# A change to a kernel

A Trainium2 kernel in Tile. Each change is traced through the code before it is run; then its result is given, and at the end why.

## The inputs

From the reference program:

~~~python
kernel_name = 'mk_gps_d1_gnn_r16_e137e6'
~~~

The reference program's inputs, by name, type and shape:

~~~text
x: float32 [625, 512]
src: int32 [10625]
dst: int32 [10625]
edge_attr_512: float32 [10625, 512]
L0_gnn_path_coeffs: float32 [64]
L0_gnn_path_indices: int32 [64, 3]
L0_mix_W_qkv: float32 [512, 1536]
L0_mix_random_matrix: float32 [64, 32]
L0_mix_W_out: float32 [512, 512]
L0_mix_b_out: float32 [512]
L0_ffn_Wr: float32 [512, 64]
L0_ffn_sWg: float32 [2, 512, 512]
L0_ffn_sWu: float32 [2, 512, 512]
L0_ffn_sWd: float32 [2, 512, 512]
L0_ffn_Wg: float32 [64, 512, 512]
L0_ffn_Wu: float32 [64, 512, 512]
L0_ffn_Wd: float32 [64, 512, 512]
~~~

## The kernel

This version passes the check below. Parts that the changes do not touch are left out, as marked.

~~~python
from contextlib import ExitStack
import concourse.bass as bass
import concourse.tile as tile
from concourse import mybir
from concourse.masks import make_identity
from concourse._compat import with_exitstack
F32 = mybir.dt.float32
F32R = mybir.dt.float32r
BF16 = mybir.dt.bfloat16
I32 = mybir.dt.int32
AF = mybir.ActivationFunctionType
ALU = mybir.AluOpType
AX = mybir.AxisListType
PSUM = bass.MemoryType.PSUM
DRAM = bass.MemoryType.DRAM
DVE, SPE = mybir.EngineType.DVE, mybir.EngineType.SP
N, D, E = 625, 512, 10625
TN, NT = 125, 5
TE, NTE = 125, 85
NPATH, NSEG, U = 64, 16, 32
WT = 2
NW = (NTE + 1) // WT
T = 8
GROUPS = [(0, 5)] + [(t, T) for t in range(5, NTE, T)]
NG = len(GROUPS)
AHEAD_P = 2
# ... lines 27 to 33 stand in the diff
CLASSES = ((15, 125), (27, 96), (54, 64), (64, 32))
EPS = 1e-5
def slots_of(place):
    return next(c for p, c in CLASSES if place < p)
def windows(g):
    return [(0,), (1, 2), (3, 4)] if g == 0 else [(j, j + 1) for j in range(0, T, WT)]
def window_of(g):
    return (GROUPS[g][0] + 1) // WT
def node_tiles(g):
    t0, nt = GROUPS[g]
    lo = int(N * TE * t0 / E) - 20
    hi = int(N * TE * (t0 + nt) / E) + 20
    return [q for q in range(NT) if lo < (q + 1) * TN and hi >= q * TN]
@with_exitstack
def tile_gps(ctx: ExitStack, tc: tile.TileContext, x, src, dst, ea, pc, pi, wqkv, rmat, wout, bout,
             wr, swg, swu, swd, wg, wu, wd, out, dbg=None):
    nc = tc.nc
    const = ctx.enter_context(tc.tile_pool(name="const", bufs=1))
# ... lines 52 to 57 stand in the diff
    psR = pre.enter_context(tc.tile_pool(name="psR", bufs=2, space=PSUM))
    psT = pre.enter_context(tc.tile_pool(name="psT", bufs=4, space=PSUM))
    psA = pre.enter_context(tc.tile_pool(name="psA", bufs=2, space=PSUM))
    attc = ExitStack()
# ... lines 62 to 67 stand in the diff
    xn_d = dram.tile([N, D], F32, name="xn_d")
    hx_d = dram.tile([N, D + NX], F32, name="hx_d")
    eps = const.tile([128, 1], F32, name="eps")
    nc.vector.memset(eps, EPS)
    warm = const.tile([128, 1], F32, name="warm")
    nc.scalar.activation(warm, eps, AF.Sqrt)
    ei = gnn.tile([NTE, 2, TE], I32, tag="st_t", name="ei", bufs=2)
    for k, s in enumerate((src, dst)):
        nc.scalar.dma_start(ei[:, k, :], s.rearrange("(t p) -> t p", p=TE))
    xb = xpool.tile([TN, NT, D], F32, name="xb")
# ... lines 78 to 80 left out
    pint = xpool.tile([1, 3 * NPATH], I32, name="pint")
    ident = const.tile([128, 128], F32, name="ident")
    make_identity(nc, ident)
    iot = const.tile([128, 128], F32, name="iot")
    nc.gpsimd.iota(iot, pattern=[[1, 128]], base=0, channel_multiplier=0, allow_small_or_imprecise_dtypes=True)
    row_i = const.tile([128, 1], I32, name="row_i")
# ... lines 87 to 93 stand in the diff
        nc.gpsimd.memset(lohi[:, 1, t0:t0 + nt], float((qs[-1] + 1) * TN))
    ef = gnn.tile([NTE, 2, TE], F32, tag="ot_t", name="ef", bufs=1)
    nc.vector.tensor_copy(ef, ei)
    t = tp([TE, 2, NTE])
    for k in range(2):
        nc.tensor.transpose(t[:, k, :], ef[:, k, :], ident[:NTE, :NTE])
    srcT = xpool.tile([TE, NTE], I32, name="srcT")
    nc.vector.tensor_copy(srcT, t[:, 0, :])
    dstT = xpool.tile([TE, NTE], F32, name="dstT")
    nc.vector.tensor_copy(dstT, t[:, 1, :])
    tb = tp([128, NW])
    nc.tensor.matmul(tb[:, 0:1], ones[0:1, :], dstT[0:1, 0:1], start=True, stop=True)
    nc.tensor.matmul(tb[:, 1:NW], ones[0:1, :], dstT[0:1, 1:NTE:WT], start=True, stop=True)
    ea_t, x1_t = {}, {}
    def load_ea(g):
        t0, nt = GROUPS[g]
        a = ring.tile([128, T, D], F32, tag="ring", name="ea_t")
        ea_t[g] = a
        nc.sync.dma_start(a[:TE, 0:nt, :], ea[t0 * TE:(t0 + nt) * TE, :].rearrange("(t p) d -> p t d", p=TE))
    def load_x1(g, rows=None):
        t0, nt = GROUPS[g]
        b = ring.tile([128, T, D], F32, tag="ring", name="x1_t")
        x1_t[g] = b
        for i in range(nt):
            nc.gpsimd.indirect_dma_start(out=b[:TE, i, :], out_offset=None, in_=xn_d if rows is None else rows,
# ... lines 119 to 122 left out
    base = xpool.tile([128, NW], F32, name="base")
    nc.vector.tensor_copy(base, tb)
    relf = xpool.tile([TE, NTE], F32, name="rel")
    nc.vector.tensor_tensor(relf[:, 0:1], dstT[:, 0:1], base[:TE, 0:1], op=ALU.subtract)
    nc.vector.tensor_tensor(relf[:, 1:].rearrange("p (w r) -> p w r", r=WT),
                            dstT[:, 1:].rearrange("p (w r) -> p w r", r=WT),
                            base[:TE, 1:].unsqueeze(2).to_broadcast([TE, NW - 1, WT]), op=ALU.subtract)
    bad, bad2 = lohi[:, 2, :], lohi[:, 3, :]
    nc.vector.tensor_tensor(bad, dstT, lohi[:, 0, :], op=ALU.is_lt)
    nc.vector.tensor_tensor(bad2, dstT, lohi[:, 1, :], op=ALU.is_ge)
    nc.vector.tensor_tensor(bad, bad, bad2, op=ALU.add)
    nc.vector.scalar_tensor_tensor(bad, relf, 0.0, bad, op0=ALU.is_lt, op1=ALU.add)
    nc.vector.scalar_tensor_tensor(bad, relf, float(U), bad, op0=ALU.is_ge, op1=ALU.add)
    nbad = xpool.tile([TE, 1], F32, name="nbad")
    nc.vector.tensor_reduce(nbad, bad, axis=AX.X, op=ALU.add)
    t = tp([128, 1])
    nc.tensor.matmul(t, ones[:TE, :], nbad, start=True, stop=True)
    slow = const.tile([128, 1], F32, name="slow")
    nc.vector.tensor_single_scalar(slow, t, 0.0, op=ALU.is_gt)
    slow_i = xpool.tile([1, 1], I32, name="slow_i")
    nc.vector.tensor_copy(slow_i, slow[0:1, :])
    mv = const.tile([TN, NT, 2], F32, name="mv")
    rs = const.tile([TN, NT], F32, name="rs")
    def stats(q):
        st = work.tile([TN, 6], F32, name="st")
# ... lines 148 to 150 left out
    def normed(dst_ap, q):
        nc.vector.reciprocal(rs[:, q:q + 1], rs[:, q:q + 1])
        nc.vector.tensor_scalar(dst_ap, xb[:, q, :], mv[:, q, 0:1], rs[:, q:q + 1], op0=ALU.subtract, op1=ALU.mult)
    xn_all = ring.tile([128, T, D], F32, tag="ring", name="xn_all")
# ... lines 155 to 162 left out
    off = xpool.tile([1, 3 * NPATH], I32, name="off")
    nc.vector.tensor_single_scalar(off, pint, 5, op=ALU.logical_shift_left)
    n0 = GROUPS[0][1]
    mv0 = const.tile([TE, n0, 2], F32, name="mv0")
    rs0 = const.tile([TE, n0, 2], F32, name="rs0")
    def norm_rows(i):
        nc.vector.reciprocal(rs0[:, i, 0:1], rs0[:, i, 0:1])
        nc.vector.scalar_tensor_tensor(rs0[:, i, 1:2], mv0[:, i, 0:1], -1.0, rs0[:, i, 0:1], op0=ALU.mult,
                                       op1=ALU.mult)
        nc.scalar.activation(x1_t[0][:TE, i, :], x1_t[0][:TE, i, :], AF.Identity, bias=rs0[:, i, 1:2],
                             scale=rs0[:, i, 0:1])
    for i in range(n0):
        st = work.tile([TN, 6], F32, name="st")
        nc.vector.bn_stats(st, x1_t[0][:TE, i, :])
        nc.vector.bn_aggr(mv0[:, i, :], st)
        nc.scalar.activation(rs0[:, i, 0:1], mv0[:, i, 1:2], AF.Sqrt, bias=eps[:TE, :])
# ... lines 179 to 181 left out
    def path_regs(b):
        _, regs = nc.values_load_multi_w_load_instructions(
            off[0:1, 3 * PB * b:3 * PB * (b + 1)], engines=[DVE], min_val=0, max_val=480,
            skip_runtime_bounds_check_because="path indices name one of 16 segments")
        return regs
    pcol = xpool.tile([128, 3], I32, name="pcol")
# ... lines 188 to 194 stand in the diff
        for h in range(2):
            nc.sync.dma_start(pcol[h * 64:(h + 1) * 64, :], pi)
            nc.sync.dma_start(ccol[h * 64:(h + 1) * 64, :], pc.rearrange("(p o) -> p o", o=1))
            nc.sync.dma_start(rr[h * 64:(h + 1) * 64, h * 32:(h + 1) * 32], rmat)
        nc.sync.dma_start(bo, bout.rearrange("(o d) -> o d", o=1).to_broadcast([TN, D]))
        nc.sync.dma_start(wr_s, wr.rearrange("(k p) e -> p k e", p=128))
    row = const.tile([128, 1], F32, name="row")
# ... lines 202 to 213 stand in the diff
        nc.vector.tensor_single_scalar(r32_i[:, 0:1], row_i, 31, op=ALU.bitwise_and)
        nc.vector.tensor_single_scalar(r32_i[:, 1:2], row_i, 5, op=ALU.arith_shift_right)
        nc.vector.tensor_copy(r32, r32_i)
        nc.vector.tensor_scalar(blk4, iot[:, 0:4], r32[:, 1:2], None, op0=ALU.is_equal)
    def constants_2():
        for g in range(NG):
            nw = len(windows(g))
            tmp = work.tile([128, 4], F32, name="tmp4")
            nc.vector.tensor_tensor(tmp[:, :nw], base[:, window_of(g):window_of(g) + nw], blk4[:, :nw], op=ALU.mult)
            nc.vector.tensor_reduce(nodeid[:, g:g + 1], tmp[:, :nw], axis=AX.X, op=ALU.add)
        nc.vector.tensor_scalar(nodeid, nodeid, r32[:, 0:1], None, op0=ALU.add)
        pf = const.tile([128, 3], F32, name="pf")
        nc.vector.tensor_copy(pf, pcol)
        nc.vector.memset(wps, 0.0)
        for h in range(2):
            s = slice(h * 64, (h + 1) * 64)
            nc.vector.tensor_scalar(wps[s, :, h], iot[s, 0:NSEG], pf[s, 2:3], ccol[s, :], op0=ALU.is_equal,
                                    op1=ALU.mult)
        nc.vector.tensor_scalar(tri, iot[:TN, 0:TN], row[:TN, :], None, op0=ALU.is_gt)
# ... lines 233 to 240 stand in the diff
    gover = keep.tile([TN, NT, NX], F32, name="gover")
    idx = keep.tile([128, NX], I32, name="idx")
    eid = keep.tile([1, NX], I32, name="eid")
# ... lines 244 to 250 stand in the diff
            skip_runtime_bounds_check_because="a permutation of the experts")
        for i in ins:
            tc.keep_in_program_order(i)
        return vs[0]
    def of_expert(s, r, v):
        if v is None:
            return s[r].rearrange("(k p) f -> p k f", p=128)
        return s.rearrange("e (k p) f -> p e k f", p=128)[:, bass.ds(v, 1)].rearrange("p o k f -> p (o k) f")
    pairs, thirds, ids = {}, {}, {}
    def load_pair(r):
        ids[r] = expert_id(r, SPE) if r >= NSTAT else None
        w = ring.tile([128, 2, 4, D], F32, tag="ring", name="wgu")
        for i, s in enumerate((wg, wu)):
# ... lines 264 to 272 stand in the diff
    def load_shared(e):
        wsh[e] = []
        for i, s in enumerate((swg, swu, swd)):
            w = wpools["S"].tile([128, 4, D], F32, tag=f"ws{i}", name=f"ws{i}")
            nc.sync.dma_start(w, s[e].rearrange("(k p) f -> p k f", p=128))
            wsh[e].append(w)
    def by_pair(ap):
        return ap.rearrange("r (s j v) -> r j s v", s=NSEG, v=2)
    def path_sum(src_t, rows, res):
# ... lines 282 to 285 left out
        for j4 in range(4):
            t = tp([128, 4, 128])
            for j in range(4):
                c = (4 * j4 + j) * 128
                nc.tensor.transpose(t[:, j, :rows], src_t[:rows, c:c + 128], ident[:rows, :rows])
            if j4:
                if sums is None:
                    sums = tp([128, 4, 128])
                sum_up(j4 - 1)
            st = gnn.tile([128, 4, 128], F32, name="st_t", bufs=2)
            nc.scalar.copy(st[:, :, :rows], t[:, :, :rows])
            yield 700
        sum_up(3)
        ot = gnn.tile([128, 4, 128], F32, name="ot_t", bufs=1)
        nc.scalar.copy(ot[:, :, :rows], sums[:, :, :rows])
        yield 300
        t = tp([128, 4, 128])
        for j4 in range(4):
            nc.tensor.transpose(t[:rows, j4, :], ot[:, j4, :rows], ident)
        res.append(t[:rows].rearrange("r a (b s v) -> r (a b) s v", s=NSEG, v=2))
        yield 430
# ... lines 307 to 318 stand in the diff
            nc.sync.dma_start(xe[:TE, 1, :], ea[bass.ds(tt * TE, TE), :])
            nc.vector.tensor_copy(ix, srcT[:, bass.ds(tt, 1)])
# ... lines 321 to 327 stand in the diff
                    nc.vector.tensor_tensor(pt[:TE, b * PB + p, :], xe[:TE, 0, bass.ds(regs[3 * p], U)],
                                            xe[:TE, 1, bass.ds(regs[3 * p + 1], U)], op=ALU.mult)
            for q in range(NT):
                s = gnn.tile([128, TN], F32, tag="sel", name="slow_s")
                nc.vector.tensor_scalar(s[:TE], iot[:TE, 0:TN], float(q * TN), dc, op0=ALU.add, op1=ALU.is_equal)
                for c in range(4):
                    t = tp([TN, D])
                    nc.tensor.matmul(t, s[:TE], pt[:TE, 16 * c:16 * c + 16, :].rearrange("p a u -> p (a u)"),
                                     start=True, stop=True)
                    a = acc[q].rearrange("r (u p) -> r u p", p=NPATH)[:, :, 16 * c:16 * c + 16]
                    nc.vector.tensor_tensor(a, t.rearrange("r (p u) -> r u p", u=U), a, op=ALU.add)
        for q in range(NT):
            res = []
            for _ in path_sum(acc[q], TN, res):
                pass
            nc.vector.tensor_tensor(by_pair(xb[:, q, :]), res[0], by_pair(xb[:, q, :]), op=ALU.add)
    watt = {}
    CH = ((0, 500), (500, 125))
    def load_watt(part, engine):
        w = att.tile([128, 4, D], F32, tag="watt", bufs=2, name=f"watt{part}")
# ... lines 348 to 352 left out
    def feature_map(part, dst_t):
        w = watt[part]
        for mm in range(2):
            ys = []
            for m in (2 * mm, 2 * mm + 1):
                y = att.tile([128, N], F32, tag="yT", bufs=2, name="yT")
                ys.append(y)
                for a, n in CH:
                    t = tp([128, 512])
# ... lines 362 to 366 left out
                    nc.scalar.copy(y[:, a:a + n], t[:, :n])
                    yield 860
            for a, n in CH:
                t = tp([128, 512])
                for j in range(2):
                    nc.tensor.matmul(t[j * 64:(j + 1) * 64, :n], rr, ys[j][:, a:a + n], start=True, stop=True)
                ex = att.tile([128, 512], F32, tag="ex", name="ex", bufs=2)
# ... lines 374 to 376 left out
                nc.vector.scalar_tensor_tensor(dst_t[:, mm, a:a + n], t[:, :n], 0.0, ex[:, :n], op0=ALU.max,
                                               op1=ALU.add)
    def attention():
        fT = att.tile([128, 2, N], F32, tag="fT", bufs=1, name="kfT")
        yield from feature_map(1, fT)
        load_watt(0, nc.sync)
        kf = att.tile([TN, NT, 256], F32, name="kf")
        kvs = []
        for mm in range(2):
            va = att.tile([TN, NT, 257], F32, name="va")
            nc.gpsimd.memset(va[:, :, 256:257], 1.0)
            for q in range(NT):
                t = tp([TN, 256])
# ... lines 390 to 394 left out
                nc.scalar.copy(va[:, q, 0:256], t)
                yield 860
            for qs in ((0, 1, 2, 3), (4,)):
                t = tp([TN, 4, 128])
                for i, q in enumerate(qs):
                    nc.tensor.transpose(t[:, i, :], fT[:, mm, q * TN:(q + 1) * TN], ident)
                nc.scalar.copy(kf[:, qs[0]:qs[0] + len(qs), mm * 128:(mm + 1) * 128], t[:, :len(qs), :])
                yield 300
            t = tp([128, 257])
# ... lines 404 to 407 left out
            kv = att.tile([128, 260], F32, name=f"kv{mm}")
            kvs.append(kv)
            nc.vector.tensor_tensor(kv[:, 0:256].rearrange("p (h f) -> p h f", h=4),
                                    t[:, 0:256].rearrange("p (h f) -> p h f", h=4),
                                    blk4.unsqueeze(2).to_broadcast([128, 4, 64]), op=ALU.mult)
            nc.vector.tensor_scalar(kv[:, 256:260], blk4, t[:, 256:257], None, op0=ALU.mult)
        load_watt(3, nc.sync)
        fT = att.tile([128, 2, N], F32, tag="fT", bufs=1, name="qfT")
        yield from feature_map(0, fT)
        zs, zTs = {}, {}
        def weighted(q):
            z = att.tile([TN, D], F32, tag="yT", name="z", bufs=2)
            zs[q] = z
            for mm in range(2):
                t = tp([TN, 260])
                nc.tensor.matmul(t, fT[:, mm, q * TN:(q + 1) * TN], kvs[mm], start=True, stop=True)
                yield 440
                rz = work.tile([TN, 4], F32, name="rz")
                nc.vector.tensor_scalar(rz, t[:, 256:260], 1e-6, None, op0=ALU.add)
# ... lines 427 to 430 left out
        def turned(q):
            t = tp([128, 4, TN])
            z = zs.pop(q)
            for k in range(4):
                nc.tensor.transpose(t[:, k, :], z[:, k * 128:(k + 1) * 128], ident[:TN, :TN])
            zTs[q] = att.tile([128, 4, TN], F32, tag="ex", name="zT", bufs=2)
            nc.scalar.copy(zTs[q], t)
            yield 430
        def projected(q):
            t = tp([TN, D])
            zT = zTs.pop(q)
# ... lines 442 to 444 left out
            nc.vector.tensor_tensor(xb[:, q, :], t, xb[:, q, :], op=ALU.add)
            mixed.add(q)
        yield from weighted(0)
        for q in range(NT):
            if q + 1 < NT:
                yield from weighted(q + 1)
            yield from turned(q)
            if q:
# ... lines 453 to 459 stand in the diff
        nc.sync.dma_start(out[q * TN:(q + 1) * TN, :], xb[:, q, :])
        yield 0
        normed(hx[:, 0:D], q)
        nc.scalar.activation(warm, eps, AF.Exp)
        yield 0
        yield 0
        t = tp([128, 4, TN])
        for k in range(4):
            nc.tensor.transpose(t[:, k, :], hx[:, k * 128:(k + 1) * 128], ident[:TN, :TN])
        hT = work.tile([128, 4, TN], F32, tag="hT", name="hT")
        nc.scalar.copy(hT, t)
        yield 430
        t = tp([TN, NX])
        for k in range(4):
            nc.tensor.matmul(t, hT[:, k, :], wr_s[:, k, :], start=(k == 0), stop=(k == 3))
        yield 430
        m8 = work.tile([TN, 8], F32, name="m8")
        nc.vector.max(m8, t)
        ng = work.tile([TN, 2], F32, name="ng")
        nc.vector.tensor_scalar(ng[:, 0:1], m8[:, 0:1], -1.0, None, op0=ALU.mult)
        nc.vector.memset(m8[:, K:8], 3e38)
        mr = work.tile([TN, NX], F32, name="mr")
        nc.vector.match_replace(mr, m8, t, -3e38)
        nc.vector.tensor_single_scalar(masks[:, q, :], mr, -3e38, op=ALU.is_equal)
        pr = work.tile([TN, NX], F32, name="pr")
        nc.scalar.activation(pr, t, AF.Exp, bias=ng[:, 0:1])
        nc.scalar.activation(warm, eps, AF.Sqrt)
        done.add(("chosen", q))
        yield 430
        nc.vector.tensor_tensor(pr, pr, masks[:, q, :], op=ALU.mult)
        nc.vector.tensor_reduce(ng[:, 1:2], pr, axis=AX.X, op=ALU.add)
        nc.vector.reciprocal(ng[:, 1:2], ng[:, 1:2])
        gt = hx[:, D:D + NX]
        nc.vector.tensor_scalar(gt, pr, ng[:, 1:2], None, op0=ALU.mult)
# ... lines 494 to 545 stand in the diff
        nc.vector.scalar_tensor_tensor(key[:, NX:NX + 1], t[:, NX:NX + 1], float(NX), row[:NX, :], op0=ALU.mult,
                                       op1=ALU.subtract)
        cmp_ = work.tile([NX, NX], F32, name="cmp_", bufs=1)
        nc.vector.tensor_scalar(cmp_[:, NSTAT:], key[:, NSTAT:NX], key[:, NX:NX + 1], None, op0=ALU.is_gt)
        nc.vector.tensor_reduce(rank, cmp_[:, NSTAT:], axis=AX.X, op=ALU.add)
        nc.vector.tensor_scalar(rank, rank, float(NSTAT), mov, op0=ALU.add, op1=ALU.mult)
        nc.vector.tensor_tensor(rank, rank, stay, op=ALU.add)
        perm = work.tile([NX, NX], F32, name="perm", bufs=1)
        perms.append(perm)
        nc.vector.tensor_scalar(perm, iot[:NX, 0:NX], rank, None, op0=ALU.is_equal)
        yield 300
        t = tp([1, NX])
        nc.tensor.matmul(t, row[:NX, :], perm, start=True, stop=True)
# ... lines 559 to 572 stand in the diff
        nc.tensor.matmul(t, idx_t, perms[0], start=True, stop=True)
        nc.vector.tensor_copy(idx, t)
        yield 1500
    acc, added, mixed, done = {}, set(), set(), set()
    last_g = {q: max(g for g in range(NG) if q in node_tiles(g)) for q in range(NT)}
    first_g = {q: min(g for g in range(NG) if q in node_tiles(g)) for q in range(NT)}
    def group_tail(g, rsb, rows):
        qs = node_tiles(g)
        sel = {}
        for q in qs:
            s = gnn.tile([128, TN], F32, name="sel")
            sel[q] = s
            nc.vector.tensor_scalar(s[:rows, :], iot[:rows, 0:TN], float(q * TN), nodeid[:rows, g:g + 1], op0=ALU.add,
                                    op1=ALU.is_equal)
        res = []
        yield from path_sum(rsb, rows, res)
        r2 = gnn.tile([128, D], F32, name="r2_t", bufs=1)
        nc.scalar.copy(by_pair(r2[:rows, :]), res[0])
        yield 0
        for q in qs:
            if g == first_g[q]:
                acc[q] = psA.tile([TN, D], F32, tag="acc", name=f"acc{q}")
            nc.tensor.matmul(acc[q], sel[q][:rows, :], r2[:rows, :], start=(g == first_g[q]), stop=(g == last_g[q]))
            yield 860
        for q in qs:
# ... lines 598 to 651 stand in the diff
                return next(gens[0])
            except StopIteration:
                gens.pop(0)
                feed()
        return None
    def step_routers():
        feed()
        cost = 0
        for gen in list(routers):
            try:
                cost += next(gen)
# ... lines 663 to 665 left out
    def pump(credit):
        feed()
        for gens in (tails, tails):
            c = step(gens)
            if c is not None:
                credit -= c
        credit -= step_routers()
        while credit > 0:
            c = step(slowly)
            if c is None:
                break
            credit -= max(c, 200)
        feed()
        return min(credit, 0)
    def prefetch():
        if "att" not in done:
            return
        if "A" not in wpools:
            attc.close()
# ... lines 685 to 690 stand in the diff
    for q in range(NT):
        t = tp([128, 4, TN])
        for k in range(4):
            nc.tensor.transpose(t[:, k, :], xns[q][:, k * 128:(k + 1) * 128], ident[:TN, :TN])
        nc.scalar.copy(xnT[:, :, q * TN:(q + 1) * TN], t)
# ... lines 696 to 701 left out
    nc.vector.tensor_scalar(slow, slow, -4096.0, None, op0=ALU.mult)
    nc.vector.tensor_scalar(relf, relf, slow[:TE], None, op0=ALU.add)
# ... lines 704 to 707 left out
    slowly.append(attention())
    dhs, rsbs, pts, ras = {}, {}, {}, {}
    def products(g, b):
        t0, nt = GROUPS[g]
        if b == 0:
            dh = gnn.tile([128, T, 32], F32, name="dh")
            dhs[g] = dh
# ... lines 715 to 721 stand in the diff
                                    ea_t[g][:TE, :nt, bass.ds(regs[3 * p + 1], U)], op=ALU.mult)
        if b == NB_ - 1:
            if g + 2 < NG:
                load_ea(g + 2)
                load_x1(g + 2)
# ... lines 727 to 733 stand in the diff
        c0 = (b % 2) * PB * U
        for r in range(WT):
            for j, w in enumerate(windows(g)):
                if r < len(w):
                    nc.tensor.matmul(ra[32 * j:32 * j + 32, c0:c0 + PB * U], dhs[g][:TE, w[r], :],
                                     pt[:TE, w[r], :, :].rearrange("p a u -> p (a u)"), start=(r == 0),
                                     stop=(r == len(w) - 1))
        if b % 2 == 1:
            nc.scalar.copy(rsbs[g].rearrange("r (u p) -> r u p", p=NPATH)[:rows, :, (b // 2) * 16:(b // 2 + 1) * 16],
                           ra[:rows, :].rearrange("r (p u) -> r u p", u=U))
    NB_ = NPATH // PB
    stream = [(g, b) for g in range(NG) for b in range(NB_)]
    debt = 0
    for gb in stream[:AHEAD_P]:
        products(*gb)
    for i, (g, b) in enumerate(stream):
        if i + AHEAD_P < len(stream):
            products(*stream[i + AHEAD_P])
# ... lines 752 to 754 left out
        if i == 5:
            constants_2()
            for q in range(NT):
                nc.gpsimd.tensor_tensor(xb[:, q, :], xb[:, q, :], bo, op=ALU.add)
        if b == NB_ - 1:
# ... lines 760 to 820 stand in the diff
            return 11.2, 1.4
        return {125: 9.0, 96: 8.5, 64: 5.5, 32: 3.0}[slots_of(it[1])], 9.7
    light = [queues[-1].pop() for _ in range(RES)][::-1]
    items = [("r", r) for r in range(NSTAT)]
    todo_pe, todo_dma = (sum(price(it)[k] for qu in queues for it in qu) for k in (0, 1))
    slope, gap = todo_pe / todo_dma, LEAD
    while any(queues):
        best = min((abs(gap + price(qu[0])[0] - slope * price(qu[0])[1]), j) for j, qu in enumerate(queues) if qu)
        it = queues[best[1]].pop(0)
        gap += price(it)[0] - slope * price(it)[1]
        items.append(it)
# ... lines 832 to 834 left out
    def overflow_gates():
        cp = moe.tile([NX, TN], F32, name="cp", bufs=1)
        nc.vector.memset(cp, float(CLASSES[-1][1]))
        c1 = moe.tile([NX, 1], F32, name="c1", bufs=1)
        for (p, c), (_, below) in zip(CLASSES[:-1], CLASSES[1:]):
            nc.vector.tensor_scalar(c1, rank, float(p), float(c - below), op0=ALU.is_lt, op1=ALU.mult)
            nc.vector.tensor_scalar(cp, cp, c1, None, op0=ALU.add)
        t = psX.tile([128, D], F32, tag="o", name="cap_t")
        nc.tensor.matmul(t[:TN, :NX], cp, ident[:NX, :NX], start=True, stop=True)
        for q in range(NT):
            nc.vector.tensor_copy(gover[:, q, :], slots[:, q, :])
            nc.vector.tensor_tensor(gover[:, q, :], t[:TN, :NX], gover[:, q, :], op=ALU.is_le)
        nc.vector.tensor_tensor(gover, gover, gates, op=ALU.mult)
# ... lines 848 to 858 left out
    def gather(it):
        n = cap(it)
        xg = moe.tile([128, D + NX], F32, name="xg", bufs=6)
        gathered[it] = xg
        if it[0] == "s":
            nc.gpsimd.dma_start(xg[:n, 0:D], hx_d[it[2] * TN:(it[2] + 1) * TN, 0:D])
        else:
            r = it[1]
            nc.gpsimd.indirect_dma_start(out=xg[:n], out_offset=None, in_=hx_d,
                                         in_offset=bass.IndirectOffsetOnAxis(ap=idx[:n, r:r + 1], axis=0))
    def fetch(it):
        if it[0] == "s":
            if it[1] not in wsh:
                load_shared(it[1])
        else:
            if it[1] not in pairs:
                load_pair(it[1])
            if it[1] not in thirds:
                load_third(it[1])
# ... lines 878 to 889 stand in the diff
                wparts[it, i] = in_parts(weights(it)[i])
    def products(t, x, w):
        n = t.shape[0]
        terms = [(x[0], w[0]), (x[1], w[0]), (x[0], w[1])]
# ... lines 894 to 896 left out
    def transposed(src_t, n, name, parts=False):
        t = psX.tile([128, 4, 128], F32, name="tx")
        for k in range(4):
            nc.tensor.transpose(t[:, k, :n], src_t[:n, k * 128:(k + 1) * 128], ident[:n, :n])
        if parts:
            return to_parts(t, name, n)
        yT = moe.tile([128, 4, 128], F32, name=name)
        nc.scalar.copy(yT[:, :, :n], t[:, :, :n])
        return yT
    def to_parts(t, name, n):
        hi = moe.tile([128, 4, 128], F32R, tag=name, name=name + "h")
        lo = moe.tile([128, 4, 128], F32R, tag="tlo", name=name + "l", bufs=3)
        nc.scalar.activation(hi[:, :, :n], t[:, :, :n], AF.Copy)
        nc.vector.tensor_tensor(lo[:, :, :n], t[:, :, :n], hi.bitcast(F32)[:, :, :n], op=ALU.subtract)
        return hi, lo
# ... lines 912 to 918 left out
    def up(it, xT):
# ... lines 920 to 923 left out
        for s0, n in blocks(cap(it)):
# ... lines 925 to 928 left out
            if n > 64:
                u = psG.tile([128, D], F32, tag="g", name="u")
                for i, t in ((0, g), (1, u)):
                    if full(it):
                        products(t[:n], xT, wparts.pop((it, i)))
                        continue
                    for k in range(4):
                        nc.tensor.matmul(t[:n], xT[:, k, :n], w[i][:, k, :], start=(k == 0), stop=(k == 3))
                rows, half, cols = slice(0, n), slice(0, n), slice(0, D)
            elif n == 64:
                for k in range(4):
                    for i in range(2):
                        nc.tensor.matmul(g[i * 64:i * 64 + 64], xT[:, k, s0:s0 + n], w[i][:, k, :], start=(k == 0),
                                         stop=(k == 3))
                u, rows, half, cols = g, slice(64, 128), slice(0, 64), slice(0, D)
            else:
                for k in range(4):
                    for i in range(4):
                        nc.tensor.matmul(g[i * 32:i * 32 + 32, 0:256], xT[:, k, s0:s0 + n],
# ... lines 948 to 950 left out
            nc.scalar.activation(s[rows, cols], g[half, cols], AF.Silu)
# ... lines 952 to 961 left out
    def up_transposed(it, ys):
# ... lines 963 to 967 left out
        yT = moe.tile([128, 4, 128], F32, name="yT")
# ... lines 969 to 1050 left out
    with tc.If(any_v > 0):
        with tc.For_i(0, NX, 1) as e:
            e_v = nc.values_load(ovf_i[0:1, bass.ds(e, 1)], min_val=0, max_val=1)
            with tc.If(e_v > 0):
                w = []
                for i, s in enumerate((wg, wu, wd)):
                    w.append(wpools["S"].tile([128, 4, D], F32, tag=f"ws{i}", name=f"wo{i}"))
                    nc.sync.dma_start(w[i], s.rearrange("e (k p) f -> p e k f", p=128)[:, bass.ds(e, 1)]
                                      .rearrange("p o k f -> p (o k) f"))
                for q in range(NT):
                    xg = moe.tile([128, D + NX], F32, name="xg", bufs=6)
                    nc.sync.dma_start(xg[:TN], hx_d[q * TN:(q + 1) * TN, :])
                    xT = transposed(xg, TN, "xT")
# ... lines 1064 to 1074 left out
                    yT = transposed(y, TN, "yT")
# ... lines 1076 to 1085 left out
def kernel(**inputs):
# ... lines 1087 to 1091 left out
    for name in _INS:
        a = _np.ascontiguousarray(inputs[name])
        arrays[f"in_{name}_dram"] = a
        args.append(nc.dram_tensor(f"in_{name}_dram", a.shape, mybir.dt.from_np(a.dtype), kind="ExternalInput").ap())
    for i, (shape, dtype) in enumerate(_OUTS):
        dt = mybir.dt.from_np(_np.dtype(dtype))
        args.append(nc.dram_tensor(f"out_{i}_dram", shape, dt, kind="ExternalOutput").ap())
# ... lines 1099 to 1102 left out
~~~

## The check

Each version is built for the chip and then run in the instruction-level simulator with its race detector on. The run must end, and the outputs must be finite and agree with the reference within bounds. A version can fail by a data race, a semaphore race, a deadlock, NaN or inf, wrong values, a read of memory that it has not written, or a refusal by the build. The simulator fills memory that was never written with NaN and refuses most reads of bytes that still belong to an earlier tile. Tile gives a tile its slot at its first write; tiles of one tag take their slots in the order in which the code first writes them, while other ready work may be reordered; a deadlock over slots is found when the kernel is built.

## Change 1, to the kernel above

~~~diff
--- before.py
+++ after.py
@@ -27,7 +27,6 @@
 CRED = 1700
 LEAD = 10.0
 RES = 5
-SHQ = 0
 PB = 8
 NX, K = 64, 6
 NSTAT = 4
@@ -52,6 +51,7 @@
     keep = ctx.enter_context(tc.tile_pool(name="keep", bufs=1))
     dram = ctx.enter_context(tc.tile_pool(name="dram", bufs=1, space=DRAM))
     ring = ctx.enter_context(tc.tile_pool(name="ring", bufs=4))
+    p8 = ctx.enter_context(tc.tile_pool(name="p8", bufs=1))
     pre = ExitStack()
     gnn = pre.enter_context(tc.tile_pool(name="gnn", bufs=2))
     work = pre.enter_context(tc.tile_pool(name="work", bufs=2))
@@ -62,6 +62,8 @@
     wrc = ctx.enter_context(ExitStack())
     ordered = ExitStack()
     ordered.enter_context(tc.manual_schedule(engines={mybir.EngineType.PE, DVE, mybir.EngineType.Activation}))
+    def block(tag, shape, dtype=F32, name="blk"):
+        return p8.tile(shape, dtype, tag=tag, name=name)
     def tp(shape, name="tp"):
         return psT.tile(shape, F32, tag="tp", name=name)
     xpool = pre.enter_context(tc.tile_pool(name="xpool", bufs=1))
@@ -87,7 +89,7 @@
     nc.gpsimd.iota(row_i, pattern=[[0, 1]], base=0, channel_multiplier=1)
     ones = const.tile([128, 128], F32, name="ones")
     nc.vector.memset(ones, 1.0)
-    lohi = gnn.tile([TE, 4, NTE], F32, tag="rsb", name="lohi")
+    lohi = work.tile([TE, 4, NTE], F32, tag="hT", name="lohi")
     for g, (t0, nt) in enumerate(GROUPS):
         qs = node_tiles(g)
         nc.gpsimd.memset(lohi[:, 0, t0:t0 + nt], float(qs[0] * TN))
@@ -188,7 +190,7 @@
     ccol = xpool.tile([128, 1], F32, name="ccol")
     rr = xpool.tile([128, 64], F32, name="rr")
     nc.gpsimd.memset(rr, 0.0)
-    bo = xpool.tile([TN, D], F32, name="bo")
+    bo = gnn.tile([TN, D], F32, tag="r2_t", name="bo", bufs=1)
     wr_s = xpool.tile([128, 4, NX], F32, name="wr_s")
     wps = xpool.tile([128, NSEG, 2], F32, name="wps")
     def small_loads():
@@ -202,12 +204,17 @@
     r32 = const.tile([128, 2], F32, name="r32")
     blk4 = const.tile([128, 4], F32, name="blk4")
     nodeid = xpool.tile([128, NG], F32, name="nodeid")
-    tri = const.tile([TN, TN], BF16, name="tri")
-    shift = const.tile([TN, TN], BF16, name="shift")
-    stay = const.tile([NX, 1], F32, name="stay")
-    mov = const.tile([NX, 1], F32, name="mov")
-    onesb = const.tile([TN, TN], BF16, name="onesb")
-    twosb = const.tile([TN, TN], BF16, name="twosb")
+    tri = xpool.tile([TN, TN], BF16, name="tri")
+    shift = xpool.tile([TN, TN], BF16, name="shift")
+    stay = xpool.tile([NX, 1], F32, name="stay")
+    mov = xpool.tile([NX, 1], F32, name="mov")
+    onesb = xpool.tile([TN, TN], BF16, name="onesb")
+    after = xpool.tile([TN, TN], BF16, name="after")
+    sides = xpool.tile([TN, TN], BF16, name="sides")
+    rowb = xpool.tile([1, TN], BF16, name="rowb")
+    plusminus = xpool.tile([1, 2 * NX], BF16, name="plusminus")
+    zrow = xpool.tile([1, 512], BF16, name="zrow")
+    onetn = xpool.tile([32, 2, 32], BF16, name="onetn")
     def constants_1():
         nc.vector.tensor_copy(row, row_i)
         r32_i = const.tile([128, 2], I32, name="r32_i")
@@ -233,8 +240,15 @@
         nc.vector.tensor_scalar(shift, ident[:TN, :TN], -1024.0, None, op0=ALU.mult)
         nc.vector.tensor_single_scalar(mov, row[:NX, :], float(NSTAT), op=ALU.is_ge)
         nc.vector.scalar_tensor_tensor(stay, row[:NX, :], float(NSTAT), row[:NX, :], op0=ALU.is_lt, op1=ALU.mult)
-        nc.vector.memset(onesb, 1.0)
-        nc.vector.memset(twosb, 2.0)
+        nc.vector.tensor_scalar(after, iot[:TN, 0:TN], row[:TN, :], None, op0=ALU.is_le)
+        nc.vector.tensor_tensor(sides, tri, after, op=ALU.subtract)
+        nc.vector.tensor_copy(rowb, iot[0:1, 0:TN])
+        nc.vector.tensor_copy(onetn[:, 0, :], ident[:32, :32])
+        nc.vector.tensor_scalar(onetn[:, 1, :], ident[:32, :32], float(TN), None, op0=ALU.mult)
+        nc.gpsimd.memset(onesb, 1.0)
+        nc.gpsimd.memset(zrow, 0.0)
+        nc.gpsimd.memset(plusminus[:, 0:NX], 1.0)
+        nc.gpsimd.memset(plusminus[:, NX:], -1.0)
     masks = keep.tile([TN, NT, NX], BF16, name="masks")
     gates = keep.tile([TN, NT, NX], F32, name="gates")
     slots = keep.tile([TN, NT, NX], I32, name="slots")
@@ -244,7 +258,7 @@
     rank = keep.tile([NX, 1], F32, name="rank")
     ovf_i = keep.tile([1, NX + 1], I32, name="ovf_i")
     wpools, raw_n = {}, [0]
-    NA, NB = 2, 2
+    NA = 3
     def expert_id(r, engine):
         ins, vs = nc.values_load_multi_w_load_instructions(
             eid[0:1, r:r + 1], engines=[engine], min_val=0, max_val=NX - 1, bass_reorder=False,
@@ -264,9 +278,9 @@
             nc.sync.dma_start(w[:, i], of_expert(s, r, ids[r]))
         pairs[r] = w
     def load_third(r):
-        i = raw_n[0] % (NA + NB)
+        i = raw_n[0] % (NA + 1)
         raw_n[0] += 1
-        w = wpools["A" if i < NA else "B"].tile([128, 4, D], F32, tag="wr", name="wr")
+        w = wpools["A"].tile([128, 4, D], F32, tag="wr", name="wr") if i < NA else block("pt0", [128, 4, D], name="wr")
         nc.sync.dma_start(w, of_expert(wd, r, ids[r]))
         thirds[r] = w
     wsh = {}
@@ -307,12 +321,11 @@
     def slow_path():
         big = ring.tile([128, T, D], F32, tag="ring", name="slow_a").rearrange("p (h a) d -> p h (a d)", h=2)
         acc = [big[:TN, 0], big[:TN, 1]]
-        acc += [gnn.tile([128, NPATH * U], F32, tag="rsb", name="slow_b")[:TN] for _ in range(2)]
-        acc.append(gnn.tile([128, NPATH * U], F32, tag="pt", name="slow_c", bufs=AHEAD_P + 1)[:TN])
+        acc += [block(b, [128, NPATH * U], name="slow_b")[:TN] for b in ("rsb0", "rsb1", "pt2")]
         for a in acc:
             nc.vector.memset(a, 0.0)
         with tc.For_i(0, NTE, 1) as tt:
-            xe = gnn.tile([128, T, PB, U], F32, tag="pt", name="slow_x", bufs=AHEAD_P + 1)
+            xe = block("pt0", [128, T, PB, U], name="slow_x")
             xe = xe.rearrange("p t a u -> p t (a u)").rearrange("p (k t) u -> p k (t u)", k=4)
             ix = work.tile([TE, 1], I32, name="slow_ix", bufs=1)
             dc = work.tile([TE, 1], F32, name="slow_dc", bufs=1)
@@ -321,7 +334,7 @@
             nc.vector.tensor_copy(dc, dstT[:, bass.ds(tt, 1)])
             nc.gpsimd.indirect_dma_start(out=xe[:TE, 0, :], out_offset=None, in_=xn_d,
                                          in_offset=bass.IndirectOffsetOnAxis(ap=ix[:, 0:1], axis=0))
-            pt = gnn.tile([128, NPATH, U], F32, tag="pt", name="slow_p", bufs=AHEAD_P + 1)
+            pt = block("pt1", [128, NPATH, U], name="slow_p")
             for b in range(NPATH // PB):
                 regs = path_regs(b)
                 for p in range(PB):
@@ -453,7 +466,7 @@
                 yield from projected(q - 1)
         yield from projected(NT - 1)
         done.add("att")
-    tab = []
+    tab, last_t, load_t, upto = [], [], [], []
     def choose(q):
         hx = work.tile([TN, D + NX], F32, tag="hx", name="hx", bufs=2)
         stats(q)
@@ -494,52 +507,52 @@
         nc.sync.dma_start(hx_d[q * TN:(q + 1) * TN, :], hx)
         nc.gpsimd.tensor_copy(gates[:, q, :], gt)
         done.add(("router", q))
+    def prepare_places():
+        nc.tensor.matmul(tab[0].rearrange("p v e s -> p (v e s)"), zrow[:, 0:32], zrow, start=True, stop=False)
+        nc.tensor.matmul(last_t[0], rowb, plusminus, start=True, stop=False)
+        nc.tensor.matmul(load_t[0], zrow[:, 0:NX], zrow[:, 0:NX + 1], start=True, stop=False)
+    def count(r):
+        if r < NT - 1:
+            nc.tensor.matmul(last_t[0][:, 0:NX], onesb, masks[:, r, :], start=False, stop=False)
+        else:
+            nc.tensor.matmul(last_t[0][:, 0:NX], after, masks[:, r, :], start=False, stop=False)
+            nc.tensor.matmul(last_t[0][:, NX:], sides, masks[:, r, :], start=False, stop=True)
+        nc.tensor.matmul(load_t[0][:, 0:NX], onesb[:, 0:NX], masks[:, r, :], start=False, stop=False)
+        nc.tensor.matmul(load_t[0][:, NX:], masks[:, r, :], onesb[:, 0:1], start=False, stop=(r == NT - 1))
     def place(q):
-        t = tp([TN, 2, NX])
         last = q == NT - 1
-        for r in range(q):
-            nc.tensor.matmul(t[:, 0, :], onesb, masks[:, r, :], start=(r == 0), stop=False)
+        pos = slots[:, q, :]
+        count(q)
         if not last:
-            nc.tensor.matmul(t[:, 0, :], shift, masks[:, q, :], start=(q == 0), stop=False)
-        nc.tensor.matmul(t[:, 0, :], tri, masks[:, q, :], start=False, stop=True)
-        if last:
-            for r in range(NT):
-                nc.tensor.matmul(t[:, 1, :], onesb if r == q else twosb, masks[:, r, :], start=(r == 0),
-                                 stop=(r == NT - 1))
-        pos = slots[:, q, :]
-        if not last:
-            nc.vector.tensor_scalar(pos, t[:, 0, :], 1024.0, None, op0=ALU.add)
+            t = tp([TN, NX])
+            for r in range(q):
+                nc.tensor.matmul(t, onesb, masks[:, r, :], start=(r == 0), stop=False)
+            nc.tensor.matmul(t, shift, masks[:, q, :], start=(q == 0), stop=False)
+            nc.tensor.matmul(t, tri, masks[:, q, :], start=False, stop=True)
+            yield 200
+            nc.vector.tensor_scalar(pos, t, 1024.0, None, op0=ALU.add)
         else:
-            rk = work.tile([TN, NX], F32, name="rk", bufs=1)
-            nc.vector.tensor_copy(rk, t[:, 0, :])
             alt = work.tile([TN, NX], F32, name="alt", bufs=1)
-            nc.vector.tensor_scalar(alt, t[:, 1, :], row[:TN, :], None, op0=ALU.add)
-            nc.vector.scalar_tensor_tensor(alt, rk, -2.0, alt, op0=ALU.mult, op1=ALU.add)
-            nc.vector.scalar_tensor_tensor(alt, masks[:, q, :], 0.0, alt, op0=ALU.is_equal, op1=ALU.mult)
-            nc.vector.tensor_tensor(pos, alt, rk, op=ALU.add)
+            nc.vector.tensor_tensor(alt, last_t[0][:, NX:], masks[:, q, :], op=ALU.mult)
+            nc.vector.tensor_tensor(pos, last_t[0][:, 0:NX], alt, op=ALU.add)
         ab = work.tile([TN, 2, NX], I32, name="ab", bufs=1)
+        nc.vector.tensor_single_scalar(ab[:, 0, :], pos, 31, op=ALU.bitwise_and)
         nc.vector.tensor_single_scalar(ab[:, 1, :], pos, 5, op=ALU.arith_shift_right)
-        nc.vector.tensor_single_scalar(ab[:, 0, :], pos, 31, op=ALU.bitwise_and)
-        bq = work.tile([TN, NX, 4], BF16, name="bq")
-        nc.vector.tensor_tensor(bq, iot[:TN, None, 0:4].to_broadcast([TN, NX, 4]),
-                                ab[:, 1, :].unsqueeze(2).to_broadcast([TN, NX, 4]), op=ALU.is_equal)
-        oa = gnn.tile([128, NX, 64], BF16, tag="pt", name="oa", bufs=AHEAD_P + 1)[:TN, :, 0:32]
-        nc.vector.tensor_tensor(oa, iot[:TN, None, 0:32].to_broadcast([TN, NX, 32]),
-                                ab[:, 0, :].unsqueeze(2).to_broadcast([TN, NX, 32]), op=ALU.is_equal)
-        vq = work.tile([TN, NX, 4, 2], BF16, name="vq", bufs=3)
-        nc.gpsimd.tensor_scalar(vq[:, :, :, 0], bq, row[:TN, :], None, op0=ALU.mult)
-        nc.gpsimd.tensor_scalar(vq[:, :, :, 1], bq, float(q), None, op0=ALU.mult)
+        abb = work.tile([TN, 2, NX], BF16, name="abb", bufs=1)
+        nc.vector.tensor_copy(abb, ab)
+        oa = block(("rsb1", "pt2")[q % 2], [128, 2, 32, NX], BF16, name="oa")[:TN, 0]
+        vq = work.tile([TN, 2, 4, NX], BF16, name="vq", bufs=3)
+        nc.vector.tensor_tensor(oa, upto[0][:TN], abb[:, 0:1, :].to_broadcast([TN, 32, NX]), op=ALU.is_equal)
+        nc.vector.tensor_tensor(vq[:, 1], upto[0][:TN, 0:4], abb[:, 1:2, :].to_broadcast([TN, 4, NX]), op=ALU.is_equal)
+        nc.vector.tensor_scalar(vq[:, 0], vq[:, 1], row[:TN, :], None, op0=ALU.mult)
+        nc.vector.tensor_scalar(vq[:, 1], vq[:, 1], float(q), None, op0=ALU.mult)
         yield 400
         for e in range(NX):
-            nc.tensor.matmul(tab[0][:, e, :, :], oa[:, e, :], vq[:, e, :, :], start=False,
-                             stop=(q == NT - 1 and e == NX - 1))
+            nc.tensor.matmul(tab[0][:, :, e, :], oa[:, :, e], vq[:, :, :, e], start=False,
+                             stop=(last and e == NX - 1))
         yield 1700
     def ordering():
-        t = tp([NX, NX + 1])
-        for r in range(NT):
-            nc.tensor.matmul(t[:, 0:NX], onesb[:, 0:NX], masks[:, r, :], start=(r == 0), stop=(r == NT - 1))
-        for r in range(NT):
-            nc.tensor.matmul(t[:, NX:NX + 1], masks[:, r, :], onesb[:, 0:1], start=(r == 0), stop=(r == NT - 1))
+        t = load_t[0]
         key = work.tile([NX, NX + 1], F32, name="key", bufs=1)
         nc.vector.scalar_tensor_tensor(key[:, 0:NX], t[:, 0:NX], float(NX), iot[:NX, 0:NX], op0=ALU.mult,
                                        op1=ALU.subtract)
@@ -559,14 +572,13 @@
         nc.vector.tensor_copy(eid, t)
         yield 200
     def tabulate():
-        tabs = work.tile([32, NX, 4, 2], F32, tag="hT", name="tabs")
+        tabs = work.tile([32, 2, NX, 4], BF16, tag="vq", name="tabs", bufs=3)
         nc.scalar.copy(tabs, tab[0])
-        idx_e = work.tile([128, NX], F32, name="idx_e", bufs=1)
+        t = tp([NX, 128])
         for sb in range(4):
-            nc.vector.scalar_tensor_tensor(idx_e[32 * sb:32 * sb + 32, :], tabs[:, :, sb, 1], float(TN),
-                                           tabs[:, :, sb, 0], op0=ALU.mult, op1=ALU.add)
-        t = tp([NX, 128])
-        nc.tensor.transpose(t, idx_e, ident)
+            for v in range(2):
+                nc.tensor.matmul(t[:, 32 * sb:32 * sb + 32], tabs[:, v, :, sb], onetn[:, v, :], start=(v == 0),
+                                 stop=(v == 1))
         idx_t = work.tile([NX, 128], F32, name="idx_t", bufs=1)
         nc.scalar.copy(idx_t, t)
         t = tp([128, NX])
@@ -598,54 +610,14 @@
             if g == last_g[q]:
                 nc.vector.tensor_tensor(xb[:, q, :], acc[q], xb[:, q, :], op=ALU.add)
                 added.add(q)
-    shared_done = set()
-    def shared_early(e, q):
-        sp = gnn.tile([128, 4, D], F32, tag="rsb", name="sh_t")
-        xg, s = sp[:TN, 0, :], sp[:TN, 1, :]
-        xT = sp[:, 2, 0:4 * TN].rearrange("p (k c) -> p k c", k=4)
-        yT = sp[:, 3, 0:4 * TN].rearrange("p (k c) -> p k c", k=4)
-        nc.gpsimd.dma_start(xg, hx_d[q * TN:(q + 1) * TN, 0:D])
-        yield 0
-        yield 0
-        t = tp([128, 4, TN])
-        for k in range(4):
-            nc.tensor.transpose(t[:, k, :], xg[:, k * 128:(k + 1) * 128], ident[:TN, :TN])
-        nc.scalar.copy(xT, t)
-        yield 430
-        for i in range(2):
-            t = tp([TN, D])
-            for k in range(4):
-                nc.tensor.matmul(t, xT[:, k, :], wsh[e][i][:, k, :], start=(k == 0), stop=(k == 3))
-                yield 860
-            if i == 0:
-                nc.scalar.activation(s, t, AF.Silu)
-            else:
-                nc.vector.tensor_tensor(s, t, s, op=ALU.mult)
-        yield 0
-        t = tp([128, 4, TN])
-        for k in range(4):
-            nc.tensor.transpose(t[:, k, :], s[:, k * 128:(k + 1) * 128], ident[:TN, :TN])
-        nc.scalar.copy(yT, t)
-        yield 430
-        t = tp([TN, D])
-        for k in range(4):
-            nc.tensor.matmul(t, yT[:, k, :], wsh[e][2][:, k, :], start=(k == 0), stop=(k == 3))
-            yield 860
-        nc.vector.tensor_tensor(xg, t, xg, op=ALU.add)
-        nc.gpsimd.dma_start(out[q * TN:(q + 1) * TN, :], xg, accum_op=ALU.add)
-        yield 0
-        shared_done.add((e, q))
     tails, routers, slowly = [], [], []
     perms = []
-    routed, shq = [0], [0]
+    routed = [0]
     def feed():
         q = routed[0]
         if q < NT and q in added and q in mixed and len(routers) < (2 if "att" in done else 1):
             routers.append(choose(q))
             routed[0] += 1
-        if not slowly and "post" in done and wsh and shq[0] < SHQ and ("router", shq[0]) in done:
-            slowly.append(shared_early(0, shq[0]))
-            shq[0] += 1
     def step(gens):
         while gens:
             try:
@@ -685,6 +657,10 @@
             for n, b in (("S", 1), ("A", NA)):
                 wpools[n] = wrc.enter_context(tc.tile_pool(name="wp" + n, bufs=b, side="right", reuse_waits="tile"))
             load_shared(0)
+            late = attc.enter_context(tc.tile_pool(name="late", bufs=1, side="right", reuse_waits="tile"))
+            upto.append(late.tile([128, 32, NX], BF16, name="upto"))
+            nc.gpsimd.iota(upto[0], pattern=[[1, 32], [0, NX]], base=0, channel_multiplier=0,
+                           allow_small_or_imprecise_dtypes=True)
     att = attc.enter_context(tc.tile_pool(name="att", bufs=1, side="right", reuse_waits="tile"))
     load_watt(1, nc.sync)
     xnT = att.tile([128, 4, N], F32, name="xnT")
@@ -715,7 +691,7 @@
             nc.vector.tensor_tensor(dh[:TE, :nt, :], iot[:TE, None, 0:32].to_broadcast([TE, nt, 32]),
                                     relf[:, t0:t0 + nt].unsqueeze(2).to_broadcast([TE, nt, 32]), op=ALU.is_equal)
         regs = path_regs(b)
-        pt = gnn.tile([128, T, PB, U], F32, name="pt", bufs=AHEAD_P + 1)
+        pt = block(f"pt{(g * NB_ + b) % (AHEAD_P + 1)}", [128, T, PB, U], name="pt")
         pts[g, b] = pt
         for p in range(PB):
             nc.vector.tensor_tensor(pt[:TE, :nt, p, :], x1_t[g][:TE, :nt, bass.ds(regs[3 * p], U)],
@@ -727,7 +703,7 @@
     def aggregate(g, b):
         rows = 32 * len(windows(g))
         if b == 0:
-            rsbs[g] = gnn.tile([128, NPATH * U], F32, name="rsb")
+            rsbs[g] = block(f"rsb{g % 2}", [128, NPATH * U], name="rsb")
         if b % 2 == 0:
             ras[0] = psR.tile([128, D], F32, name="ra")
         ra, pt = ras[0], pts.pop((g, b))
@@ -760,61 +736,48 @@
             tails.append(group_tail(g, rsbs.pop(g), 32 * len(windows(g))))
         debt = pump(debt + (CRED if GROUPS[g][1] == T else CRED // 2))
         prefetch()
-    zrow = work.tile([1, 512], BF16, tag="vq", name="zrow", bufs=3)
-    nc.vector.memset(zrow, 0.0)
-    tab.append(psR.tile([32, NX, 4, 2], F32, tag="ra", name="tab"))
-    nc.tensor.matmul(tab[0].rearrange("p e s v -> p (e s v)"), zrow[:, 0:32], zrow, start=True, stop=False)
+    while "att" not in done:
+        pump(CRED)
+    prefetch()
+    tab.append(psR.tile([32, 2, NX, 4], F32, tag="ra", name="tab"))
+    last_t.append(psA.tile([TN, 2 * NX], F32, tag="acc", name="last_t"))
+    load_t.append(psR.tile([NX, NX + 1], F32, tag="ra", name="load_t"))
+    prepare_places()
     order = ordering()
     places = [place(q) for q in range(NT)]
     ahead = 0
-    def fill():
-        credit = 500
-        while credit > 0:
-            c = step(slowly)
-            if c is None:
-                break
-            credit -= max(c, 200)
-    while "att" not in done:
-        pump(CRED)
-    prefetch()
-    done.add("post")
     while NT - 1 not in added:
         step(tails)
         step_routers()
         if ahead < 3 and ("chosen", ahead) in done:
             next(places[ahead])
+            next(places[ahead])
             ahead += 1
-        fill()
     todo = [0, 1, 2, 3]
     while ("router", NT - 1) not in done:
         step_routers()
-        if todo and ahead < NT - 1 and ("chosen", ahead) in done and ahead - todo[0] < 3:
+        if todo and ahead < NT - 1 and ("chosen", ahead) in done and ahead - todo[0] < 2:
+            next(places[ahead])
             next(places[ahead])
             ahead += 1
         elif todo and todo[0] < ahead:
             next(places[todo.pop(0)], None)
-        fill()
     while todo:
         next(places[todo.pop(0)], None)
     for g_ in [places[4], order, places[4], order, tabulate()]:
         next(g_, None)
-        fill()
     for g_ in places + [order]:
         next(g_, None)
     if dbg:
         nc.sync.dma_start(dbg["xb"].rearrange("(q p) d -> p q d", p=TN), xb)
         nc.sync.dma_start(dbg["idx"], idx)
-    while slowly:
-        pump(1200)
-        prefetch()
+    attc.close()
     pre.close()
     ordered.close()
     moe = ctx.enter_context(tc.tile_pool(name="moe", bufs=2, reuse_waits="tile"))
-    hpool = ctx.enter_context(tc.tile_pool(name="hpool", bufs=2, reuse_waits="tile"))
-    wpools["B"] = ctx.enter_context(tc.tile_pool(name="wpB", bufs=NB, reuse_waits="tile"))
     psG = ctx.enter_context(tc.tile_pool(name="psG", bufs=4, space=PSUM, reuse_waits="tile"))
     psX = ctx.enter_context(tc.tile_pool(name="psX", bufs=2, space=PSUM, reuse_waits="tile"))
-    sh = [("s", e, q) for e in range(2) for q in range(NT) if (e, q) not in shared_done]
+    sh = [("s", e, q) for e in range(2) for q in range(NT)]
     queues = [sh] + [[("r", r) for r in range(NSTAT, NX) if slots_of(r) == c] for _, c in CLASSES]
     def price(it):
         if it[0] == "s":
@@ -878,12 +841,14 @@
     def weights(it):
         return wsh[it[1]] if it[0] == "s" else (pairs[it[1]][:, 0], pairs[it[1]][:, 1], thirds[it[1]])
     def in_parts(w):
-        hi = hpool.tile([128, 4, D], F32R, name="whi")
+        i = parts_n[0] % 2
+        parts_n[0] += 1
+        hi = block(("pt1", "rsb0")[i], [128, 4, D], F32R, name="whi")
         nc.scalar.activation(hi, w, AF.Copy)
-        lo = hpool.tile([128, 4, D], F32R, name="wlo")
+        lo = block(("pt2", "rsb1")[i], [128, 4, D], F32R, name="wlo")
         nc.vector.tensor_tensor(lo, w, hi.bitcast(F32), op=ALU.subtract)
         return hi, lo
-    wparts = {}
+    wparts, parts_n = {}, [0]
     def split(it, which):
         if it[0] == "r" and slots_of(it[1]) == TN:
             for i in which:
~~~

### Trace

1. Hunks in order.
- `SHQ`, `shared_early`, `fill`, `hpool`, `wpB` go; `NA = 3`.
- New pool `p8` (bufs=1) through `block`, with tags pt0, pt1, pt2, rsb0, rsb1.
- `lohi` moves to `work` tag "hT"; `bo` moves to `gnn` tag "r2_t", bufs=1.
- The constants `tri`, `shift`, `stay`, `mov`, `onesb` and the old `zrow` move to `xpool`; new are `after`, `sides`, `rowb`, `plusminus`, `onetn`.
- `load_third` uses three `wpA` slots, then pt0.
- `slow_path` takes rsb0, rsb1, pt2, pt0, pt1.
- `prepare_places` and `count` fill PSUM tiles `tab` and `load_t` (tag "ra") and `last_t` (tag "acc").
- `place` gains a yield, `abb`, and new layouts of `oa` and `vq`.
- `ordering` reads `load_t`; `tabulate` uses matmuls with `onetn`.
- `prefetch` opens `late` and writes `upto`.
- `products` and `aggregate` use the p8 tags; the driver loops change; `in_parts` uses p8.

2. Stream slots. `pt` goes to `pt{(g*8+b)%3}`: steps 0, 1, 2, 3 give pt0, pt1, pt2, pt0, and the last step 87 gives pt0. `products(i+2)` reuses the tag of step i-1, whose reader `aggregate(i-1)` was issued one trip earlier. `rsb{g%2}` alternates as the two old slots did. Every shape under these tags is 8192 bytes per partition: 8·8·32·4, 2048·4, 4·512·4 and 2·32·64·2. The rotation equals the old one.

3. Does `bo` block `r2_t`? `bo` is written in `small_loads` and last read at `i == 5` by the GpSimd adds. The first `r2` is written in `group_tail(0)`, appended at `b == NB_ - 1`, i = 7. The reads precede it and depend on nothing from the tails. `lohi` is last read by the `nbad` reduce, long before the first `hT`; tag "hT" has two slots.

4. SBUF space. The 40 KiB of p8 replace 24 + 16 KiB of `gnn` before `pre.close()`. Afterwards they replace `hpool` (32 KiB) and `wpB` (16 KiB). `wpA` grows by 8 KiB and `late` adds 4096 bytes where `att` stood. The total cannot be formed from the printed lines.

5. PSUM slots. `psR` has two slots, now `tab` and `load_t`, both first written after the last `ra`. `last_t` needs an "acc" slot. Group 10 has t0 = 77, lo = 546, so `node_tiles(10) = [4]`. Group 9 has lo = 487, hi = 586, tiles [3, 4]. Group 8 has hi = 507+20 = 527 and opens `acc4`. So `acc3` ends in tail 9, `acc4` in tail 10, and `last_t` needs the slot of `acc3`.

6. Is tail 9 issued before `prepare_places`? PE runs in program order under `manual_schedule`. Tail 9 is appended at i = 79. It has 4+1+1+1+2 = 9 yields, and the step after them issues the add that reads `acc3`. `pump` steps `tails` twice per trip, so trips 79 to 86 give 16 steps against 10 needed, and earlier tails likewise finish within their group. The release of `acc3` precedes the seed matmul, so no cycle forms.

7. Accumulation bits. The Trainium skill page "PSUM — Partial Sum Buffer" states that a first matmul clears the bits of its bank on the quadrants it writes, and that later matmuls add where the bit is set. The seed of `tab` covers [32, 512], of `last_t` [125, 128], of `load_t` [64, 65], each wholly and each in its own bank. All later writes have `start=False` and add. In `tabulate`, block sb opens with `start=(v == 0)` after block sb-1 closed; the clear takes bits only, so the finished columns survive.

8. Values of the last tile. Let S be the count in tiles 0 to 3, b_p the chosen rows before p, c the count in tile 4. The old `tri` gives the exclusive rank, so `tri[k,p] = (p > k)`, and `after[k,p] = (p <= k)`. The first half is p + S + (c - b_p). The second half is -p + b_p - (c - b_p). A chosen row sums to S + b_p, the old `rk`. An unchosen row gets p + S + c - b_p; the old form was rk + (2S + c + p - 2rk) = S + c + p - b_p. They agree. Each DVE instruction takes one PSUM input.

9. Precision. `abb` holds 0 to 31 and `pos >> 5`, below 64 since pos < 1024 + 625, all exact in bf16. Row numbers up to 124, q up to 4 and 125 in `onetn` are exact. Slots below S + 125 receive exactly one row, so each `tab` entry is a single such value and the bf16 `tabs` is exact. `t[e, 32sb+a] = row + 125·q` matches the old transposed `idx_e`.

10. Operands. `tab[0][:, :, e, :]` has 2×4 columns at steps 256 and 1 inside one bank, matching `vq[:, :, :, e]` in the order (v, s). The stationary `oa[:, :, e]` steps 64 elements and `tabs[:, v, :, sb]` steps 4; both stay within the partition. The iota into bf16 `upto` passes `allow_small_or_imprecise_dtypes=True`, values 0 to 31. It is written by `prefetch()`, called after `"att"` is done and before any `place`.

11. Driver, first loop. Tail 10 has 8 yields; trip 87 takes two steps, leaving about seven trips. Each `place(ahead)` takes two `next` calls and writes `oa`: q = 0 on rsb1, q = 1 on pt2, q = 2 on rsb1. rsb1 was last used by group 9 and pt2 by step 86, both finished; group 10 holds rsb0. The old `oa` had three slots and the guard `ahead < 3` is unchanged, but now there are two.

12. Can `ahead` reach 3 there? It needs `("chosen", 2)` in `done` by the third or a later trip. Tile 2 leaves `node_tiles` after lo ≥ 375: group 7 has lo = 369, so `added` gains 2 in tail 7, near i = 68. `mixed` gains 2 only near the end of attention. Attention cost is roughly 2×(8×860 per copy plus left-out yields) for the feature maps and further tens of thousands of credits, against 88×1700 ≈ 145,000 with tails and routers deducted. Whether attention ends just at the stream's end or earlier depends on left-out yields.

13. Both cases. `choose` reaches "chosen" on its sixth step and ends on its seventh. If attention ends late, router 0 is already running or done, since `mixed` gains 0 four tiles earlier; routers 1 and 2 follow once their tiles are mixed and `routers` has room. But extra pumps in `while "att" not in done` also step tail 10, shortening the first loop. If attention ends early, `prefetch` fires in the stream and tiles 0 to 2 are chosen before the loop, so trips 1, 2, 3 run places 0, 1, 2.

14. Consequence when `ahead` reaches 3. The DVE write of `oa(2)` needs the rsb1 slot, freed only after the 64 matmuls of place 0, issued in the second loop. PE reaches them only after the rest of tail 10, whose `acc4` matmul and the transposes of `choose` sit earlier in PE order. Tail 10's remaining PE work needs ACT copies, `wps` and the earlier `sel`, not later DVE work. Place 3 is not started, but router 3's steps interleave: its router matmuls need only `hT`, and its `normed` was issued earlier if tile 3 was added near i = 84. In the second loop, trip 1 runs router 4's `stats`, then `3 - 0 < 2` is false and `todo.pop(0)` issues place 0's matmuls. `count(2)` and `tp` slots remain: four slots, held by place 2's `t` (read before `oa`), tail tiles read by ACT, and the `tp` tiles of `choose`. No PE instruction ahead of place 0's matmuls waits on DVE work behind `oa(2)`, unless router 3 lags, so the stall resolves.

15. Second loop. The guard `< 2` starts place 3 (pt2) only after place 1's matmuls. Place 4 (rsb1) follows the draining of `todo`; its first `next` runs `count(4)`, closing `load_t` before `order` reads it.

16. Expert phase. `hi`/`lo` alternate over two tag pairs, as `hpool` had two slots each. Thirds have 3+1 slots against the former 2+2. The loop order is left out.

17. Weighing. No certain fault appears. The riskiest access is the write of `oa(2)` into rsb1 while place 0 is unread; `next(places[todo.pop(0)], None)` closes it. A slot deadlock is the possible failure; a pass is expected.

Verdict before the run: it passes the check (chance of passing: 62 in 100).

### Result

The version deadlocked.

~~~text
DeadlockException: Deadlock detected!
Tile whi_9317 (needed by I-9318, InstActivation from kernel.py::847) is waiting for a slot of tag 'pt1' of pool 'p8' (bufs=1); all of that tag's slots are held by whi_9291.
Tile ws0_13201 (needed by I-13202, InstDMACopy from kernel.py::291) is waiting for a slot of tag 'ws0' (without tag= or offset=, a tile's tag is its name) of pool 'wpS' (bufs=1); all of that tag's slots are held by ws0_8591.
Tile ws1_13203 (needed by I-13204, InstDMACopy from kernel.py::291) is waiting for a slot of tag 'ws1' (without tag= or offset=, a tile's tag is its name) of pool 'wpS' (bufs=1); all of that tag's slots are held by ws1_8593.
Tile ws2_13205 (needed by I-13206, InstDMACopy from kernel.py::291) is waiting for a slot of tag 'ws2' (without tag= or offset=, a tile's tag is its name) of pool 'wpS' (bufs=1); all of that tag's slots are held by ws2_8595.
Tile whi_9365 (needed by I-9366, InstActivation from kernel.py::847) is waiting for a slot of tag 'rsb0' of pool 'p8' (bufs=1); all of that tag's slots are held by whi_9295.
Tile oa_8764 (needed by I-8766, InstTensorTensor from kernel.py::545) is waiting for a slot of tag 'rsb1' of pool 'p8' (bufs=1); all of that tag's slots are held by oa_8696.
If the tiles on a line above must be live at the same time, raise bufs= for their tag or give some of them another tag.
  line 1064, in kernel: with tile.TileContext(nc) as tc:
~~~

## Trying a fix

The last line is the root: `oa_8764` waits for `rsb1`, held by `oa_8696`. Between them lie 68 numbers, enough for places 1 and 2 with some router and tail steps, too few for 64 table matmuls plus those places. So they are `oa(2)` and `oa(0)`, and `ahead` reached 3 in the first loop. Place 0's matmuls are issued only in the second loop. DVE stands at `oa(2)`; a router step behind it, likely router 3's, holds up PE work ahead of place 0's matmuls: a cycle. The `whi` and `ws` lines are later tiles whose readers wait behind it. Two tags replaced three slots, yet `ahead < 3` stayed. At most two places may be open, as the second loop's `< 2` already demands; a third tag would cost space.

~~~diff
--- before.py
+++ after.py
@@ -750,5 +750,5 @@
         step(tails)
         step_routers()
-        if ahead < 3 and ("chosen", ahead) in done:
+        if ahead < 2 and ("chosen", ahead) in done:
             next(places[ahead])
             next(places[ahead])
~~~

Now `oa(2)` is issued only after place 0's matmuls, so its wait points backwards in PE order. The new risk is trips: the second loop must start places 2 and 3 and drain enough to reach them. Router 4 has at most one step behind it on entry, leaving six trips; two starts and four drains need six, so the count just suffices. A fault in the left-out expert loop could still have been hidden; a pass is likelier. Chance of passing: 72 in 100.

The patched version passed the check.

The pass confirms that `ahead < 2` removes the deadlock; the closing edge through a router step, a guess, stays unproven, as does the flat claim that the `whi` and `ws` readers wait behind it. It was not run on a chip. "The last line" is the sixth and last slot line. The numbers 8696 and 8764 differ by 68, so 67 lie between them. A third tag need not cost space: `pt1` is already in `p8` with the same 8192 bytes, and its last use in the stream is step 85. The patch cures the fault and gives up preparing place 2 in the first loop. `while todo:` still assumes started places, but it can drain places 2 and 3 itself: only the two starts and the drains of places 0 and 1 have to fall in the second loop, four trips and not six.

## Why change 1 failed

A bufs=1 slot is freed only after its holder's last access, here its last reader, so on the engines that `manual_schedule` lists neither those readers nor anything ahead of them on their engine may need work that stands behind the waiting write on its own engine. Issuing the readers before that write is the sure way. The passing kernel had the same guard, protected by `bufs=AHEAD_P + 1`, three slots for `oa`; `("rsb1", "pt2")[q % 2]` leaves two, and the third write waits on the first place's table matmuls.

On a chip. The build stops while the instructions are being ordered, so no program exists and nothing reaches a chip.

The trace in hindsight. Step 11 found the mismatch ("had three slots ... now there are two") and step 14 dismissed it: "No PE instruction ahead of place 0's matmuls waits on DVE work behind `oa(2)`, unless router 3 lags, so the stall resolves." The exception was never tested.

Step 14 dated router 3 by `added` alone, but `feed` also demands `q in mixed` and `len(routers) < (2 if "att" in done else 1)`, so router 3 can trail router 2. It placed router 4's `stats` in trip 1 of the second loop, but `step` calls `feed` as tail 10 ends, so with room in `routers` the `step_routers()` of the first loop's last trip already issues it. It also took tail 10's ACT copies to be free of later DVE work, but Activation is ordered too: a router's `nc.scalar.activation(pr, t, AF.Exp, bias=ng[:, 0:1])` whose `ng` is written behind `oa(2)` can hold up every later ACT copy, and with it the PE work that needs that copy. The second loop's guard had been cut from `< 3` to `< 2` while the first loop's had not, which was printed; the patched version makes the two agree.

Step 17 named `next(places[todo.pop(0)], None)` as closing the risk, but that call comes after the blocked write. In step 12, 88×1700 is 149,600, not about 145,000, and the eight trips of group 0 get half: the credit sum is 80×1700 + 8×850 = 142,800.

To carry over. When a change cuts a tile's slots while engines run in program order, compare every loop's run-ahead guard with the new slot count. Where a write is issued before the readers that free its slot, follow each ordered engine, Activation included, from that write to those readers.
